# A change to a kernel

A Trainium2 kernel in Tile for eight cores. Each change is traced through the code before it is run; then its result is given, and at the end why.

## The inputs

From the reference program:

~~~python
kernel_name = 'mk_audio_tower_d1_tok_audfeat256_r4_5776eb'
~~~

The reference program's inputs, by name, type and shape, before any split over the cores:

~~~text
x: bfloat16 [8, 750, 64]
L0_tok_w_real: bfloat16 [64, 64, 16]
L0_tok_w_imag: bfloat16 [64, 64, 16]
L0_tok_phases: bfloat16 [16]
L0_attn_W_ih_0: bfloat16 [256, 64]
L0_attn_W_hh_0: bfloat16 [256, 256]
L0_attn_b_ih_0: bfloat16 [256]
L0_attn_b_hh_0: bfloat16 [256]
L0_attn_W_ih_1: bfloat16 [256, 256]
L0_attn_W_hh_1: bfloat16 [256, 256]
L0_attn_b_ih_1: bfloat16 [256]
L0_attn_b_hh_1: bfloat16 [256]
L0_attn_fc_w: bfloat16 [64, 256]
L0_attn_fc_b: bfloat16 [64]
L0_ffn_w1s: bfloat16 [255, 64]
L0_ffn_b1s: bfloat16 [255]
L0_ffn_w2s: bfloat16 [255, 64, 64]
L0_ffn_b2s: bfloat16 [255, 64]
~~~

## The kernel

This version passes the check below.

~~~python
import itertools
import concourse.bass as bass
import concourse.tile as tile
from concourse import mybir
from concourse.masks import make_identity
F32, BF, F16, I32 = mybir.dt.float32, mybir.dt.bfloat16, mybir.dt.float16, mybir.dt.int32
A = mybir.AluOpType
AF = mybir.ActivationFunctionType
AX = mybir.AxisListType
ET = mybir.EngineType
L, C, CP = 12, 62, 63
WARM = 14
TOL = 2.0 ** -9
NT = 6
PIECES = ((0, 2), (2, 4), (4, 5), (5, 6))
def input_shard_spec():
    return {"x": (("core_a", "core_b", "hbm"), None, None)}
def kernel(tc, ins, outs):
    nc = tc.nc
    out = outs[0]
    g = lambda n: ins["L0_" + n][tuple(slice(None) for _ in ins["L0_" + n].shape)]
    x = ins["x"][:, :, :]
    mm = nc.tensor.matmul
    with tc.sbuf_pool(name="const", bufs=1) as cp:
        T = lambda shape, dt, name: cp.tile(shape, dt, name=name)
        idb = T([128, 128], BF, "idb")
        idh = T([128, 128], F16, "idh")
        I2 = T([128, 64], F16, "I2")
        warm = T([128, 512], BF, "warm")
        xx = T([128, 832], BF, "xx")
        xe = T([128, 384], BF, "xe")
        xT = T([128, NT, 132], BF, "xT")
        ph = T([128, 16], BF, "ph")
        off = T([128, 1], F32, "off")
        w2 = T([128, 64, 16], BF, "w2")
        w2r = T([128, 16, 64], BF, "w2r")
        wT = T([128, 8, 128], F16, "wT")
        Wst = T([128, 3, 2, 256], BF, "Wst")
        WT = T([128, 3, 2, 256], BF, "WT")
        U0s = T([128, 2, 64], BF, "U0s")
        U0 = T([66, 256], BF, "U0")
        b1 = T([128, 256], BF, "b1")
        fcs = T([64, 256], BF, "fcs")
        fcT = T([128, 2, 64], BF, "fcT")
        fcb = T([128, 64], BF, "fcb")
        w1s = T([128, 2, 64], BF, "w1s")
        w1T = T([128, 256], BF, "w1T")
        fb1 = T([128, 2], BF, "fb1")
        pb1 = T([128, 2], F32, "pb1")
        nb1 = T([128, 1], F32, "nb1")
        fb2 = T([128, 2, 64], BF, "fb2")
        W2 = [T([128, 4 << e, 64], BF, f"W2_{e}") for e in range(5)]
        W2t = T([128, 4, 64], BF, "W2t")
        ones = T([128, 128], BF, "ones")
        onec = T([128, 1], BF, "onec")
        eps = T([128, 1], F32, "eps")
        Pm = T([128, 256], BF, "Pm")
        Jm = T([128, 127], BF, "Jm")
        Iq = T([128, 2, 256], BF, "Iq")
        Sel = T([128, 2, 35], BF, "Sel")
        cur = [T([128, 2, 64], F16, f"cur{i}") for i in range(2)]
        cur2 = [T([128, 2, 64], F16, f"curb{i}") for i in range(2)]
        h = T([128, NT, 64], F32, "h")
        h2 = T([128, NT, 64], F32, "h2")
        zT = T([66, NT, 128], F16, "zT")
        zT2 = T([66, NT, 128], F16, "zT2")
        H0 = T([128, L, 2, CP], F16, "H0")
        H1 = T([128, 2, NT, 128], F16, "H1")
        Esv = T([128, 2, 2, C], F16, "Esv")
        res = T([128, NT, 64], BF, "res")
        ev = [T([128, 8, (b - a) * 64], BF, f"ev{a}") for a, b in PIECES]
        flag = T([1, 1], I32, "flag")
        mv = T([128, NT, 2], F32, "mv")
        rs = T([128, NT], F32, "rs")
        nm = T([128, NT], F32, "nm")
        z2 = T([128, NT, 64], F32, "z2")
        zz = T([128, NT, 128], F16, "zz")
        zzT = T([128, NT, 128], F16, "zzT")
        ccT = T([128, NT, 128], BF, "ccT")
        ab = T([128, NT, 256], F32, "ab")
        gl = T([128, NT, 256], F32, "gl")
        zd = T([128, NT, 128], F16, "zd")
        PmR = T([128, 5, 128], BF, "PmR")
        GG = T([128, NT, 35], F32, "GG")
        GT = T([128, NT, 2, 128], BF, "GT")
        Ak = [T([128, 5, 128], F16, f"Ak{i}") for i in range(2)]
        Y = [T([128, 35, 64], BF, f"Y{i}") for i in range(2)]
        YU = [T([128, 8, 64], BF, f"YU{i}") for i in range(2)]
        nc.vector.memset(warm[:], 0.0)
        nc.vector.memset(off[0:64], 0.25)
        nc.vector.memset(off[64:128], 0.5)
        nc.vector.memset(xe[:], 0.0)
        nc.vector.memset(xT[:, :, 62:64], 0.0)
        nc.vector.memset(xT[:, :, 126:132], 0.0)
        nc.vector.memset(b1[:], 0.0)
        nc.vector.memset(fcb[:], 0.0)
        nc.vector.memset(fb1[:], 0.0)
        nc.vector.memset(w1s[:, 1, :], 0.0)
        nc.vector.memset(fb2[:, 1, :], 0.0)
        make_identity(nc, idb[:])
        xd = lambda o, dims: bass.AP(tensor=x.tensor, offset=o, ap=dims)
        row = lambda n: g(n).unsqueeze(0)
        load = nc.sync.dma_start
        load(out=ph[:], in_=g("tok_phases").partition_broadcast(128))
        load(out=w2[0:64], in_=g("tok_w_real"))
        load(out=w2[64:128], in_=g("tok_w_imag"))
        for b in range(2):
            load(out=xx[62 * b:62 * b + 62, :], in_=xd(64 * b, [[768, 62], [1, 832]]))
        for b in range(2):
            w = 384 - 64 * b
            load(out=xe[b:b + 1, 0:w], in_=xd((744 + b) * 64, [[w, 1], [1, w]]))
        load(out=U0s[:], in_=g("attn_W_ih_0").rearrange("(m p) k -> p m k", p=128))
        for i, n in enumerate(("W_hh_0", "W_ih_1", "W_hh_1")):
            load(out=Wst[:, i], in_=g("attn_" + n).rearrange("(m p) k -> p m k", p=128))
        load(out=U0[64:65, :], in_=row("attn_b_ih_0"))
        load(out=U0[65:66, :], in_=row("attn_b_hh_0"))
        load(out=b1[0:1, :], in_=row("attn_b_ih_1"))
        load(out=b1[1:2, :], in_=row("attn_b_hh_1"))
        load(out=fcs[:], in_=g("attn_fc_w")[:, :])
        load(out=fcb[0:1, :], in_=row("attn_fc_b"))
        load(out=w1s[:, 0], in_=g("ffn_w1s")[0:128, :])
        load(out=w1s[0:127, 1], in_=g("ffn_w1s")[128:255, :])
        load(out=fb1[:, 0:1], in_=g("ffn_b1s")[0:128].unsqueeze(1))
        load(out=fb1[0:127, 1:2], in_=g("ffn_b1s")[128:255].unsqueeze(1))
        w2s = g("ffn_w2s")
        for hh in range(2):
            pt = slice(64 * hh, 64 * hh + 64)
            for q, a, n in ((0, 0, 1), (1, 1 + hh, 1), (2, 3 + 2 * hh, 2)):
                load(out=W2t[pt, q:q + n], in_=w2s[a:a + n].rearrange("f d o -> d f o"))
        load(out=fb2[:, 0], in_=g("ffn_b2s")[0:128, :])
        load(out=fb2[0:127, 1], in_=g("ffn_b2s")[128:255, :])
        for e in range(5):
            n = 2 ** e
            base = 8 * n - 1
            for hh in range(2):
                v = w2s[base + hh * 4 * n:base + (hh + 1) * 4 * n].rearrange("f d o -> d f o")
                load(out=W2[e][hh * 64:hh * 64 + 64], in_=v)
        def constants():
            nc.gpsimd.memset(zT[64:66, :, :], 1.0)
            nc.gpsimd.memset(eps[:], 1e-5)
            nc.gpsimd.memset(ones[:], 1.0)
            nc.gpsimd.memset(H0[:, L - 1, :, 0:1], 0.0)
            nc.gpsimd.memset(H1[:].rearrange("p k i (b c) -> p (k i b) c", b=2)[:, :, 62:64], 0.0)
            nc.gpsimd.memset(onec[:], 1.0)
        def path_constants():
            nc.gpsimd.memset(Iq[:], 0.0)
            for q in range(2):
                nc.gpsimd.tensor_copy(Iq[:, q, 128 * q:128 * q + 128], idb[:])
            nc.gpsimd.memset(Pm[:, 0:1], 0.0)
            nc.gpsimd.memset(Pm[:, 255:256], -1.0)
            nc.gpsimd.tensor_tensor(Jm[:], idb[:, 0:127], idb[:, 127:128].to_broadcast([128, 127]), A.subtract)
            for lv in range(7):
                n = 2 ** lv
                ch = Pm[:, 2 * n - 1:4 * n - 1].rearrange("p (n s) -> p n s", s=2)
                par = Pm[:, n - 1:2 * n - 1]
                nc.gpsimd.tensor_tensor(ch[:, :, 0], par, idb[:, n - 1:2 * n - 1], A.subtract)
                nc.gpsimd.tensor_tensor(ch[:, :, 1], par, Jm[:, n - 1:2 * n - 1], A.add)
            for hh in range(2):
                half = slice(64 * hh, 64 * hh + 64)
                nc.gpsimd.tensor_copy(PmR[:, 0:4, half], Pm[:, 7 + 4 * hh:11 + 4 * hh].unsqueeze(2).to_broadcast([128, 4, 64]))
                nc.gpsimd.tensor_copy(PmR[:, 4:5, half], Pm[:, 1 + hh:2 + hh].unsqueeze(2).to_broadcast([128, 1, 64]))
        def newton_rstd(r, var, pool, w):
            v = pool.tile([128, w], F32, name="nv", tag=f"nw{w}", bufs=3)
            a = pool.tile([128, w], F32, name="na", tag=f"nb{w}", bufs=3)
            yield nc.vector.tensor_scalar(v[:], var, 1e-5, 0.5, A.add, A.mult)
            yield nc.vector.tensor_scalar(r.bitcast(I32), v[:].bitcast(I32), -0.5, 1593272584.0, A.mult, A.add)
            for c in (1.50087896, 1.50000057):
                yield nc.vector.tensor_tensor(a[:], r, r, A.mult)
                yield nc.vector.tensor_tensor(a[:], a[:], v[:], A.mult)
                yield nc.vector.scalar_tensor_tensor(r, a[:], c, r, A.subtract, A.mult)
        with tc.psum_pool(name="pre", bufs=2, reuse_waits="tile") as pre, tc.sbuf_pool(name="sp", bufs=1) as sp:
            ptile = lambda shape, dt, name: pre.tile(shape, dt, name=name, tag="pre", bufs=2)
            slot = lambda j: (j + 1) % NT
            p1 = tc.psum_pool(name="p1", bufs=1, reuse_waits="tile")
            pp = p1.__enter__()
            with tc.manual_schedule(engines={ET.PE, ET.Activation, ET.DVE, ET.Pool}):
                ttile = lambda shape, dt, name: pp.tile(shape, dt, name=name, tag="t", bufs=2)
                pw = [pp.tile([128, 4, 64], F32, name="pw", tag="pw", bufs=2) for _ in range(2)]
                phcs = {}
                pwm = ttile([128, 512], F32, "pwm")
                def dummy(n):
                    for _ in range(n):
                        mm(pwm[:], lhsT=warm[:, 0:128], rhs=warm[:], start=True, stop=True)
                dummy(8)
                INV, MAGIC = 0.15915494309189535, 12582912.0
                u = sp.tile([128, 16], F32, name="u")
                kf = sp.tile([128, 16], F32, name="kf")
                cs = sp.tile([128, 16], F32, name="cs")
                chl = sp.tile([128, 2, 16], F16, name="chl")
                Dg = sp.tile([128, 2, 16, 64], F16, name="Dg")
                nc.vector.tensor_copy(idh[:], idb[:])
                nc.vector.tensor_tensor(I2[:], idb[:, 0:64], idb[:, 64:128], A.add)
                nc.vector.tensor_scalar(u[:], ph[:], INV, off[:], A.mult, A.add)
                nc.vector.tensor_scalar(kf[:], u[:], MAGIC, MAGIC, A.add, A.subtract)
                nc.vector.tensor_sub(u[:], u[:], kf[:])
                nc.scalar.activation(cs[:], u[:], AF.Sin, scale=6.2831850)
                nc.scalar.preload_act_table(AF.Sqrt)
                for q in range(2):
                    nc.scalar.copy(w2r[:, 8 * q:8 * q + 8], w2[:, :, 8 * q:8 * q + 8].rearrange("p c k -> p k c"))
                def diag(eng, hl, q):
                    k = slice(8 * q, 8 * q + 8)
                    eng.tensor_tensor(Dg[:, hl, k], I2[:].unsqueeze(1).to_broadcast([128, 8, 64]),
                                      chl[:, hl, k].unsqueeze(2).to_broadcast([128, 8, 64]), A.mult)
                px = ttile([128, NT, 128], BF, "px")
                for r in range(NT):
                    nc.tensor.transpose(px[:, r, 0:124], xx[0:124, 128 * r:128 * r + 128], idb[0:124, 0:124])
                pe = ptile([128, 3, 128], BF, "pe")
                for r in range(3):
                    nc.tensor.transpose(pe[:, r], xe[:, 128 * r:128 * r + 128], idb[:])
                def xput(copy, r0, r1):
                    copy(xT[:, r0:r1, 0:128].rearrange("p r (b c) -> p r b c", b=2)[:, :, :, 0:62],
                         px[:, r0:r1, 0:124].rearrange("p r (b c) -> p r b c", b=2))
                nc.vector.tensor_copy(chl[:, 0], cs[:])
                nc.vector.tensor_sub(chl[:, 1], cs[:], chl[:, 0])
                diag(nc.gpsimd, 1, 1)
                diag(nc.vector, 0, 0)
                diag(nc.vector, 1, 0)
                diag(nc.vector, 0, 1)
                xput(nc.scalar.copy, 0, 3)
                xput(nc.vector.tensor_copy, 3, 6)
                nc.vector.tensor_copy(xT[:, 0:3, 0:128].rearrange("p r (b c) -> p r b c", b=2)[:, :, :, 62:63],
                                      pe[:, :, 0:2].unsqueeze(3))
                constants()
                def wtrans(i, copy=None):
                    pwt = ttile([128, 2, 256], BF, "pwt")
                    for k in range(2):
                        for m in range(2):
                            nc.tensor.transpose(pwt[:, k, m * 128:m * 128 + 128], Wst[:, i, m, k * 128:k * 128 + 128], idb[:])
                    if copy is None:
                        return lambda: nc.vector.tensor_copy(WT[:, i], pwt[:])
                    copy(WT[:, i], pwt[:])
                for q in range(2):
                    for t in range(2):
                        for m in range(4):
                            k = 8 * q + 2 * m + t
                            for hl in range(2):
                                mm(pw[q][64 * t:64 * t + 64, m], lhsT=w2r[:, k], rhs=Dg[:, hl, k],
                                   start=(m == 0 and hl == 0), stop=(hl == 1), skip_group_check=True)
                    ms = slice(4 * q, 4 * q + 4)
                    nc.scalar.copy(wT[:, ms, 0:64], pw[q][:])
                    nc.vector.tensor_sub(wT[:, ms, 64:128], pw[q][:], wT[:, ms, 0:64])
                pu = ptile([64, 256], BF, "pu")
                for m in range(2):
                    nc.tensor.transpose(pu[:, m * 128:m * 128 + 128], U0s[:, m], idb[:])
                nc.scalar.copy(U0[0:64, :], pu[:])
                wtrans(0, nc.scalar.copy)
                wtrans(1, nc.vector.tensor_copy)
                mv1 = sp.tile([128, NT, 2], F32, name="mv1")
                rs1 = sp.tile([128, NT], F32, name="rs1")
                st1 = sp.tile([128, NT, 6], F32, name="st1")
                xc = sp.tile([128, NT, 64], F32, name="xc")
                z1 = sp.tile([128, NT, 64], F16, name="z1")
                def conv(j, m0=0, m1=8):
                    v = slot(j)
                    if m0 == 0:
                        pool, tag = (pre, "pre") if v == 4 else (pp, "pw" if v == 1 else "phc")
                        phcs[v] = pool.tile([128, 64], F32, name="phc", tag=tag, bufs=2)
                    for m in range(m0, m1):
                        d, r = divmod(j + m, 6)
                        for hl in range(2):
                            mm(phcs[v][:], lhsT=xT[:, r, d:d + 128], rhs=wT[:, m, 64 * hl:64 * hl + 64],
                               start=(m == 0 and hl == 0), stop=(m == 7 and hl == 1))
                def bn(v):
                    yield nc.vector.bn_stats(out=st1[:, v], in_=phcs[v][:])
                    yield nc.vector.bn_aggr(out=mv1[:, v], in_=st1[:, v])
                def keep(v):
                    nc.vector.tensor_copy(h[:, v], phcs[v][:])
                def scale(v):
                    nc.vector.tensor_scalar(z1[:, v], h[:, v], mv1[:, v, 0:1], rs1[:, v:v + 1], A.subtract, A.mult)
                def root(v):
                    nc.scalar.activation(rs1[:, v:v + 1], mv1[:, v, 1:2], AF.Sqrt, bias=eps[:])
                def inverse(v):
                    nc.vector.reciprocal(rs1[:, v:v + 1], rs1[:, v:v + 1])
                def zput(a, b):
                    pz = ptile([64, 3, 128], F16, "pz")
                    for v in range(a, b):
                        nc.tensor.transpose(pz[:, v - a], z1[:, v], idh[:])
                    nc.vector.tensor_copy(zT[0:64, a:b, :], pz[:, 0:b - a])
                def newton(mvj, r, eng):
                    v = sp.tile([128, 1], F32, name="nv", tag="nv1", bufs=3)
                    a = sp.tile([128, 1], F32, name="na", tag="na1", bufs=3)
                    yield eng.tensor_scalar(v[:], mvj[:, 1:2], 1e-5, 0.5, A.add, A.mult)
                    yield eng.tensor_scalar(r.bitcast(I32), v[:].bitcast(I32), -0.5, 1593272584.0, A.mult, A.add)
                    for c in (1.50087896, 1.50000057):
                        yield eng.tensor_scalar(a[:], v[:], r, r, A.mult, A.mult)
                        yield eng.tensor_scalar(r, a[:], c, r, A.subtract, A.mult)
                def run(*gens):
                    gens = list(gens)
                    while gens:
                        gens = [x for x in gens if next(x, None) is not None]
                conv(5)
                conv(0)
                conv(1)
                run(bn(0))
                root(0)
                b1s, b2s = bn(1), bn(2)
                keep(0)
                run(b1s)
                root(1)
                nc.scalar.preload_act_table(AF.Gelu)
                inverse(0)
                keep(1)
                next(b2s)
                scale(0)
                inverse(1)
                next(b2s)
                scale(1)
                run(newton(mv1[:, 2], rs1[:, 2:3], nc.gpsimd))
                conv(2)
                copy2 = wtrans(2)
                zput(0, 1)
                conv(3, 0, 4)
                copy2()
                keep(2)
                n3 = itertools.chain(bn(3), newton_rstd(rs1[:, 3:4], mv1[:, 3, 1:2], sp, 1))
                run(itertools.islice(n3, 2))
                keep(3)
            def fc_weights():
                pf = ptile([128, 2, 64], BF, "pf")
                for k in range(2):
                    nc.tensor.transpose(pf[:, k], fcs[:, k * 128:k * 128 + 128], idb[0:64, 0:64])
                nc.vector.tensor_copy(fcT[:], pf[:])
            def w1_weights():
                p1 = ptile([64, 256], BF, "p1t")
                for m in range(2):
                    nc.tensor.transpose(p1[:, m * 128:m * 128 + 128], w1s[:, m], idb[:])
                nc.vector.tensor_copy(w1T[0:64, :], p1[:])
                nc.vector.tensor_copy(w1T[64:128, :], p1[:])
            def late_weights():
                nc.vector.memset(nb1[:], -3.0e38)
                nc.vector.tensor_copy(pb1[:], fb1[:])
                nc.vector.tensor_scalar(nb1[0:127], fb1[0:127, 0:1], -1.0, None, A.mult)
                for q in range(2):
                    for b, a, w in ((1, 1, 1), (2, 3, 2)):
                        nc.vector.tensor_tensor(Sel[:, q, b:b + w], Iq[:, q, a:a + w], Iq[:, q, a + w:a + 2 * w], A.add)
                    nc.vector.tensor_copy(Sel[:, q, 0:1], Iq[:, q, 0:1])
                    for e in range(5):
                        w = 2 ** e
                        with nc.allow_low_precision("sums of zeros and a one"):
                            nc.vector.tensor_reduce(Sel[:, q, 3 + w:3 + 2 * w], Iq[:, q, 8 * w - 1:16 * w - 1].rearrange("p (m q) -> p q m", q=w),
                                                    AX.X, A.add)
            def zv(l):
                return zT[:, slot(l // 2), 64 * (l % 2):64 * (l % 2) + C]
            def h1(l, k=slice(None)):
                if l < 0:
                    return H1[:, k, NT - 1, 63:63 + C]
                return H1[:, k, l // 2, 64 * (l % 2):64 * (l % 2) + C]
            def h0(l, k):
                return H0[:, l, k, 1:1 + C] if l >= 0 else H0[:, L - 1, k, 0:C]
            class Steps:
                def __init__(self, pool):
                    self.pool, self.p0, self.p1 = pool, {}, {}
                def u0(self, i, l, last=False):
                    ps = self.p0[i] = self.pool.tile([128, 2, C], F32, name="ps0", tag="t", bufs=2)
                    for m in range(2):
                        mm(ps[:, m], lhsT=U0[:, m * 128:m * 128 + 128], rhs=zv(l), start=(m == 0), stop=(last and m == 1), skip_group_check=True)
                def hh0(self, i, l):
                    for k in range(2):
                        for m in range(2):
                            mm(self.p0[i][:, m], lhsT=WT[:, 0, k, m * 128:m * 128 + 128], rhs=h0(l - 1, k), start=False, stop=(k == 1), skip_group_check=True)
                def tanh0(self, i, l):
                    nc.scalar.activation(H0[:, l, :, 1:1 + C], self.p0.pop(i)[:], AF.Tanh)
                def b1(self, i):
                    ps = self.p1[i] = self.pool.tile([128, 2, C], F32, name="ps1", tag="pw", bufs=2)
                    for m in range(2):
                        mm(ps[:, m], lhsT=b1[:, m * 128:m * 128 + 128], rhs=ones[:, 0:C], start=(m == 0), stop=False, skip_group_check=True)
                def ih1(self, i, l, last=False):
                    for k in range(2):
                        for m in range(2):
                            mm(self.p1[i][:, m], lhsT=WT[:, 1, k, m * 128:m * 128 + 128], rhs=h0(l, k), start=False, stop=(last and k == 1), skip_group_check=True)
                def hh1(self, i, l):
                    for k in range(2):
                        for m in range(2):
                            mm(self.p1[i][:, m], lhsT=WT[:, 2, k, m * 128:m * 128 + 128], rhs=h1(l - 1, k), start=False, stop=(k == 1), skip_group_check=True)
                def tanh1(self, i, l):
                    nc.scalar.activation(h1(l), self.p1.pop(i)[:], AF.Tanh)
            def fc(j):
                po = ptile([128, 64], F32, "po")
                for k in range(2):
                    mm(po[:], lhsT=H1[:, k, j], rhs=fcT[:, k], start=(k == 0), stop=False)
                mm(po[:], lhsT=ones[:], rhs=fcb[:], start=False, stop=True)
                yield nc.vector.tensor_add(h2[:, j], h[:, slot(j)], po[:])
                st = sp.tile([128, 6], F32, name="bnst", tag="bnst", bufs=6)
                yield nc.vector.bn_stats(out=st[:], in_=h2[:, j])
                yield nc.vector.bn_aggr(out=mv[:, j], in_=st[:])
            def normal(j):
                for dst in (zz[:, j, 0:64], z2[:, j]):
                    yield nc.vector.tensor_scalar(dst, h2[:, j], mv[:, j, 0:1], rs[:, j:j + 1], A.subtract, A.mult)
                yield low(j) or True
            def touch(pool, weights):
                pw = pool.tile([1, 4], F32, name="touch", tag="phc", bufs=2)
                for w in weights:
                    mm(pw[:], lhsT=onec[:], rhs=w[:, 0:4, 0], start=True, stop=True)
            def batch(a, b):
                v, w, r = sp.tile([128, b - a], F32, name="bv"), sp.tile([128, b - a], F32, name="bw"), rs[:, a:b]
                p = nc.gpsimd
                p.tensor_scalar(v[:], mv[:, a:b, 1], 1e-5, 0.5, A.add, A.mult)
                p.tensor_scalar(r.bitcast(I32), v[:].bitcast(I32), -0.5, 1593272584.0, A.mult, A.add)
                for c in (1.50087896, 1.50000057):
                    p.tensor_tensor(w[:], r, r, A.mult)
                    p.tensor_tensor(w[:], w[:], v[:], A.mult)
                    p.tensor_scalar(w[:], w[:], c, None, A.subtract)
                    p.tensor_tensor(r, w[:], r, A.mult)
                p.tensor_scalar(w[:], r, -1.0, None, A.mult)
                p.tensor_tensor(nm[:, a:b], mv[:, a:b, 0], w[:], A.mult)
            def shift(j, eng):
                eng.tensor_scalar(nm[:, j:j + 1], mv[:, j, 0:1], rs[:, j:j + 1], -1.0, A.mult, A.mult)
            def normal_act(j):
                for dst in (zz[:, j, 0:64], z2[:, j]):
                    nc.scalar.activation(dst, h2[:, j], AF.Identity, bias=nm[:, j:j + 1], scale=rs[:, j:j + 1])
            def low(j):
                nc.vector.tensor_sub(zz[:, j, 64:128], z2[:, j], zz[:, j, 0:64])
            def ztr(j, eng=nc.scalar.copy):
                pz = ptile([128, 128], F16, "pz2")
                nc.tensor.transpose(pz[:], zz[:, j], idh[:])
                eng(zzT[:, j], pz[:])
                for hh in range(2):
                    eng(zd[64 * hh:64 * hh + 64, j], pz[0:64])
            def score(j):
                pS = ptile([128, 2, 128], F32, "pS")
                for q in range(2):
                    mm(pS[:, q], lhsT=w1T[:, 128 * q:128 * q + 128], rhs=zzT[:, j], start=(q == 0), stop=(q == 1), skip_group_check=True)
                nc.vector.tensor_scalar(ccT[:, j], pS[:, 0], nb1[:], None, A.is_gt)
                return pS
            def magnitude(j, pS, q):
                nc.scalar.activation(ab[:, j, 128 * q:128 * q + 128], pS[:, q], AF.Abs, bias=pb1[:, q:q + 1])
            def gelu(j):
                nc.scalar.activation(gl[:, j], ab[:, j], AF.Gelu)
            def scored(j):
                pS = score(j)
                for q in range(2):
                    magnitude(j, pS, q)
                gelu(j)
            def masked(j, a, b, pool, tag="pa"):
                pa = pool.tile([128, 4, 128], F32, name="pa", tag=tag, bufs=2)
                for s in range(a, b):
                    mm(pa[:, s - a], lhsT=PmR[:, s], rhs=ccT[:, j], start=(s == a), stop=(s == b - 1), skip_group_check=True)
                nc.vector.scalar_tensor_tensor(Ak[j % 2][:, a:b], pa[:, 0:b - a], -0.5,
                                               zd[:, j].unsqueeze(1).to_broadcast([128, b - a, 128]), A.is_gt, A.mult)
            def onpath(j):
                pq = ptile([128, 2, 128], F32, "pq")
                for q in range(2):
                    mm(pq[:, q], lhsT=Pm[:, 128 * q:128 * q + 128], rhs=ccT[:, j], start=(q == 0), stop=(q == 1), skip_group_check=True)
                return pq
            def gated(j, pq):
                nc.vector.scalar_tensor_tensor(GT[:, j].rearrange("p q t -> p (q t)"), pq[:].rearrange("p q t -> p (q t)"), -0.5, gl[:, j],
                                               A.is_gt, A.mult)
            def gates(j):
                pgg = ptile([128, 35], F32, "pgg")
                for q in range(2):
                    mm(pgg[:], lhsT=GT[:, j, q], rhs=Sel[:, q], start=(q == 0), stop=(q == 1))
                nc.scalar.copy(GG[:, j], pgg[:])
            def ysum(j, py):
                for q in range(2):
                    mm(py[:, j], lhsT=GT[:, j, q], rhs=fb2[:, q], start=(j == 0 and q == 0), stop=False, skip_group_check=True)
                for src, n in ((YU[j % 2], 4 if j < NT - 1 else 8), (Y[j % 2][:, 19:35], 0 if j < NT - 1 else 16)):
                    for q in range(n):
                        mm(py[:, j], lhsT=idb[:], rhs=src[:, q], start=False, stop=False, skip_group_check=True)
                nc.vector.tensor_add(res[:, j], h2[:, j], py[:, j])
            class Experts:
                def __init__(self, j, pool, fill):
                    self.j, self.pool, self.fill, self.pt = j, pool, fill, None
                def bank(self):
                    return self.pool.tile([128, 8, 64], F32, name="pt", tag="pt", bufs=3)
                def slip(self, k):
                    for fn in self.fill.get(k, ()):
                        fn()
                def gate(self, pt, q0, w):
                    j = self.j
                    nc.vector.tensor_tensor(Y[j % 2][:, q0:q0 + w], pt[:, 0:w], GG[:, j, q0:q0 + w].unsqueeze(2).to_broadcast([128, w, 64]), A.mult)
                def upper(self):
                    Aj = Ak[self.j % 2]
                    self.top, self.mid = self.bank(), self.bank()
                    mm(self.top[:, 0:4], lhsT=Aj[:, 4], rhs=W2t[:], start=True, stop=True)
                    self.slip(0)
                    for s in range(4):
                        for e in range(3):
                            n = 1 << e
                            mm(self.mid[:, n - 1:2 * n - 1], lhsT=Aj[:, s], rhs=W2[e][:, s * n:(s + 1) * n],
                               start=(s == 0 and e == 0), stop=(s == 3), skip_group_check=True)
                        if s == 2:
                            self.slip(1)
                            if self.j:
                                self.gate(self.top, 0, 4)
                def leaves(self, a, b, pt=None):
                    Yj, Uj, Aj = Y[self.j % 2], YU[self.j % 2], Ak[self.j % 2]
                    for u in range(a, b):
                        v, s = divmod(u, 4)
                        if s == 0:
                            self.pt = self.bank() if pt is None or v < 2 else pt
                        if v == 2 and self.j == NT - 1:
                            if s == 0:
                                for e0, e1 in ((0, 6), (6, 8)):
                                    pt = self.pt if e0 == 0 else self.bank()
                                    for k in range(4):
                                        mm(pt[:, 0:e1 - e0], lhsT=Aj[:, k], rhs=W2[4][:, 16 * k + 8 + e0:16 * k + 8 + e1], start=(k == 0), stop=(k == 3),
                                           skip_group_check=True)
                                        if e0 == 0:
                                            self.slip(9 + k)
                                    self.gate(pt, 27 + e0, e1 - e0)
                            continue
                        rhs = W2[3][:, s * 8:s * 8 + 8] if v == 0 else W2[4][:, 16 * s + 8 * v - 8:16 * s + 8 * v]
                        mm(self.pt[:], lhsT=Aj[:, s], rhs=rhs, start=(s == 0), stop=(s == 3), skip_group_check=True)
                        if u == 0:
                            self.slip(2)
                            if not self.j:
                                self.gate(self.top, 0, 4)
                            self.gate(self.mid, 4, 7)
                        if u == 1:
                            self.slip(3)
                        if 3 <= u < 11:
                            self.slip(u + 1)
                        if s < 3:
                            continue
                        self.gate(self.pt, 11 + 8 * v, 8)
                        if v == 0:
                            nc.gpsimd.tensor_tensor(Uj[:], Yj[:, 0:8], Yj[:, 11:19], A.add)
                            nc.gpsimd.tensor_tensor(Uj[:, 0:3], Uj[:, 0:3], Yj[:, 8:11], A.add)
                        if v == 1 and self.j < NT - 1:
                            nc.gpsimd.tensor_tensor(Uj[:], Uj[:], Yj[:, 19:27], A.add)
                        if v == 2:
                            nc.gpsimd.tensor_tensor(Uj[:], Uj[:], Yj[:, 27:35], A.add)
                            nc.gpsimd.tensor_tensor(Uj[:, 0:4], Uj[:, 0:4], Uj[:, 4:8], A.add)
                            self.slip(12)
            with tc.manual_schedule(engines={ET.PE, ET.Activation, ET.DVE, ET.Pool}):
                n = L + WARM
                ls = [(-WARM + i) % L for i in range(n)]
                st = Steps(pp)
                st.u0(0, ls[0], last=True)
                for i in range(n + 1):
                    if i < n:
                        l = ls[i]
                        if i > 0:
                            st.hh0(i, l)
                        st.tanh0(i, l)
                        if l == L - 1 and WARM - L <= i < n - 1:
                            nc.vector.tensor_copy(Esv[:, 0], H0[:, L - 1, :, 1:1 + C])
                    if i > 0:
                        l = ls[i - 1]
                        st.ih1(i - 1, l, last=(i == 1))
                        if i == WARM + 3:
                            run(fc(0))
                            run(newton(mv[:, 0], rs[:, 0:1], nc.vector))
                            run(normal(0))
                        if i > 1:
                            st.hh1(i - 1, l)
                        st.tanh1(i - 1, l)
                        if l == L - 1 and WARM - L <= i - 1 < n - 1:
                            nc.vector.tensor_copy(Esv[:, 1], h1(L - 1))
                    if i == 0:
                        zput(1, 2)
                        conv(3, 4, 8)
                        run(itertools.islice(n3, 3), bn(4))
                        scale(2)
                        run(newton(mv1[:, 4], rs1[:, 4:5], nc.gpsimd))
                        path_constants()
                        keep(4)
                    if 0 < i < 5:
                        conv(4, 2 * i - 2, 2 * i)
                    if i == 1:
                        run(itertools.islice(n3, 3))
                    if i == 2:
                        zput(2, 3)
                        run(n3)
                        scale(3)
                    if i == 4:
                        zput(3, 4)
                        n5 = itertools.chain(bn(5), newton_rstd(rs1[:, 5:6], mv1[:, 5, 1:2], sp, 1))
                        run(itertools.islice(n5, 2))
                        keep(5)
                        run(itertools.islice(n5, 2))
                        scale(4)
                    if i == 5:
                        run(itertools.islice(n5, 3))
                    if i == 6:
                        zput(4, 5)
                        run(n5)
                        scale(5)
                    if i == 8:
                        zput(5, 6)
                    if i == 9:
                        fc_weights()
                    if i == 14:
                        w1_weights()
                    if i + 1 < n:
                        st.u0(i + 1, ls[i + 1])
                    if i < n:
                        st.b1(i)
                    if i == 10:
                        late_weights()
                    k = i - (WARM + 3)
                    if k == 2:
                        run(fc(1))
                        n1 = newton_rstd(rs[:, 1:2], mv[:, 1, 1:2], sp, 1)
                    if k == 4:
                        run(fc(2))
                    if k == 5:
                        ztr(0, nc.vector.tensor_copy)
                        run(itertools.islice(n1, 3))
                    if k == 6:
                        pS = score(0)
                        run(itertools.islice(n1, 3))
                        run(fc(3))
                    if k == 7:
                        magnitude(0, pS, 0)
                        masked(0, 4, 5, pp, "phc")
                        run(n1)
                        masked(0, 0, 4, pp, "phc")
                        shift(1, nc.vector)
                    if k == 8:
                        magnitude(0, pS, 1)
                        gelu(0)
                    if i in (15, 16):
                        touch(pp, [W2t] if i == 15 else W2[0:2])
                pq = onpath(0)
                gated(0, pq)
                normal_act(1)
                low(1)
                run(fc(4))
                D = sp.tile([128, 2, 2, C], F32, name="D")
                dm = sp.tile([128, 1], F32, name="dm")
                di = sp.tile([128, 1], BF, name="di")
                ends = (H0[:, L - 1, :, 1:1 + C], h1(L - 1))
                nc.gpsimd.tensor_sub(D[:, 0], ends[0], Esv[:, 0])
                nc.gpsimd.tensor_sub(D[:, 1], ends[1], Esv[:, 1])
                def spread():
                    nc.vector.tensor_reduce(dm[:], D[:].rearrange("p a b c -> p (a b c)"), AX.X, A.max, apply_absolute_value=True)
                    nc.vector.tensor_scalar(di[:], dm[:], TOL, None, A.is_gt)
                def verdict():
                    pd = ptile([1, 1], F32, "pd")
                    mm(pd[:], lhsT=di[:], rhs=onec[:], start=True, stop=True)
                    nc.vector.tensor_copy(flag[:], pd[:])
                p1.__exit__(None, None, None)
                with tc.psum_pool(name="p4", bufs=1, reuse_waits="tile") as pp:
                    py = pp.tile([128, NT, 64], F32, name="py")
                    def filling(j):
                        f = {k: [] for k in range(13)}
                        add = lambda k, fn, *args: f[k].append(lambda: fn(*args))
                        if j + 1 < NT:
                            add(1, scored, j + 1)
                            add(3, masked, j + 1, 4, 5, pp)
                            add(3, masked, j + 1, 0, 4, pp)
                            f[4].append(lambda: gated(j + 1, onpath(j + 1)))
                            add(8, gates, j + 1)
                        if j + 2 < NT:
                            add(7, normal_act, j + 2)
                            add(8, low, j + 2)
                            add(11, ztr, j + 2)
                        if j > 0:
                            add(10, ysum, j - 1, py)
                        return f
                    def first(again=False):
                        f = {k: [] for k in range(13)}
                        add = lambda k, fn, *args: f[k].append(lambda: fn(*args))
                        add(1, gates, 0)
                        add(2, ztr, 1)
                        add(4, scored, 1)
                        if not again:
                            add(3, spread)
                        add(6, masked, 1, 4, 5, pp)
                        add(6, masked, 1, 0, 4, pp)
                        f[7].append(lambda: gated(1, onpath(1)))
                        add(7, normal_act, 2)
                        if not again:
                            add(5, verdict)
                        add(8, low, 2)
                        f[0].append(lambda: run(fc(5)))
                        add(0, batch, 2, 6)
                        add(12, gates, 1)
                        add(12, ztr, 2)
                        t = Experts(0, pp, f)
                        t.upper()
                        return t
                    t0 = first()
                    t0.leaves(0, 10)
                    bad = nc.values_load(flag[:], min_val=0, max_val=128)
                    with tc.If(bad > 0):
                        nc.vector.tensor_copy(cur[0][:, :, 1:63], H0[:, L - 1, :, 0:C])
                        nc.vector.tensor_copy(cur[1][:, :, 1:63], h1(-1))
                        nc.vector.tensor_copy(zT2[:, 0:5], zT[:, 1:6])
                        nc.vector.tensor_copy(zT2[:, 5:6], zT[:, 0:1])
                        with tc.For_i(0, C, 1):
                            with tc.For_i(0, L, 1) as l:
                                ps = [ptile([128, 2, C], F32, f"ps{i}") for i in range(2)]
                                zl = zT2[:].rearrange("p i t -> p (i t)")[:, bass.ds(l * 64, C)]
                                for i in range(2):
                                    for m in range(2):
                                        mw = slice(m * 128, m * 128 + 128)
                                        if i == 0:
                                            mm(ps[0][:, m], lhsT=U0[:, mw], rhs=zl, start=(m == 0), stop=False, skip_group_check=True)
                                        else:
                                            mm(ps[1][:, m], lhsT=b1[:, mw], rhs=ones[:, 0:C], start=(m == 0), stop=False, skip_group_check=True)
                                        for w, r in (((0, 0),), ((1, 0), (2, 1)))[i]:
                                            for k in range(2):
                                                mm(ps[i][:, m], lhsT=WT[:, w, k, mw], rhs=cur[r][:, k, 1:63], start=False,
                                                   stop=(k == 1 and w != 1), skip_group_check=True)
                                    nc.scalar.activation(cur[i][:, :, 1:63], ps[i][:], AF.Tanh)
                                nc.vector.tensor_copy(H1[:].rearrange("p k i t -> p k (i t)")[:, :, bass.ds(l * 64, C)], cur[1][:, :, 1:63])
                            for i in range(2):
                                nc.vector.tensor_copy(cur2[i][:, :, 1:62], cur[i][:, :, 1:62])
                                nc.vector.tensor_copy(cur[i][:, :, 2:63], cur2[i][:, :, 1:62])
                                nc.vector.memset(cur[i][:, :, 1:2], 0.0)
                        for j in range(2):
                            run(fc(j))
                            run(newton(mv[:, j], rs[:, j:j + 1], nc.vector))
                            run(normal(j))
                        ztr(0)
                        for j in range(2, 5):
                            run(fc(j))
                        scored(0)
                        masked(0, 4, 5, pp)
                        masked(0, 0, 4, pp)
                        gated(0, onpath(0))
                        first(True).leaves(0, 10, t0.pt)
                    t0.leaves(10, 12)
                    for j in range(1, NT):
                        t = Experts(j, pp, filling(j))
                        t.upper()
                        t.leaves(0, 12)
                    ysum(NT - 1, py)
            with tc.collective(replica_groups=[list(range(8))], shared_outs=[e[:] for e in ev], sems=len(PIECES)) as c:
                for i, (a, b) in enumerate(PIECES):
                    inc = c.remote_dma_broadcast_einops(ev[i][:], res[:, a:b].rearrange("p j o -> p (j o)"), remote_sem=c.sems[i],
                                                        repeat="R p f -> S p R f")
                    c.wait_inc(c.sems[i], inc, acquire=[ev[i][:]])
            for i, (a, b) in enumerate(PIECES):
                for j in range(a, b):
                    for bb in range(2):
                        w = C if 2 * j + bb < 3 else C - 1
                        dst = bass.AP(tensor=out[:, :, :].tensor, offset=(2 * j + bb) * 64, ap=[[768, w], [735 * 64, 8], [1, 64]])
                        eng = nc.scalar if i == len(PIECES) - 1 and bb else nc.sync
                        eng.dma_start(out=dst, in_=ev[i][64 * bb:64 * bb + w, :, 64 * (j - a):64 * (j - a) + 64])
~~~

## The check

Each version is built for the chip and then run in the instruction-level simulator with its race detector on. The run must end, and the outputs must be finite and agree with the reference within bounds. A version can fail by a data race, a semaphore race, a deadlock, NaN or inf, wrong values, a read of memory that it has not written, or a refusal by the build. The simulator fills memory that was never written with NaN and refuses most reads of bytes that still belong to an earlier tile. Tile gives a tile its slot at its first write; tiles of one tag take their slots in the order in which the code first writes them, while other ready work may be reordered; a deadlock over slots is found when the kernel is built.

## Change 1, to the kernel above

~~~diff
--- before.py
+++ after.py
@@ -403,8 +403,6 @@
                     p.tensor_tensor(r, w[:], r, A.mult)
                 p.tensor_scalar(w[:], r, -1.0, None, A.mult)
                 p.tensor_tensor(nm[:, a:b], mv[:, a:b, 0], w[:], A.mult)
-            def shift(j, eng):
-                eng.tensor_scalar(nm[:, j:j + 1], mv[:, j, 0:1], rs[:, j:j + 1], -1.0, A.mult, A.mult)
             def normal_act(j):
                 for dst in (zz[:, j, 0:64], z2[:, j]):
                     nc.scalar.activation(dst, h2[:, j], AF.Identity, bias=nm[:, j:j + 1], scale=rs[:, j:j + 1])
@@ -539,9 +537,8 @@
                         l = ls[i - 1]
                         st.ih1(i - 1, l, last=(i == 1))
                         if i == WARM + 3:
-                            run(fc(0))
-                            run(newton(mv[:, 0], rs[:, 0:1], nc.vector))
-                            run(normal(0))
+                            c0, c1 = (itertools.chain(fc(j), newton(mv[:, j], rs[:, j:j + 1], nc.vector), normal(j)) for j in range(2))
+                            run(itertools.islice(c0, 5))
                         if i > 1:
                             st.hh1(i - 1, l)
                         st.tanh1(i - 1, l)
@@ -590,23 +587,17 @@
                         late_weights()
                     k = i - (WARM + 3)
                     if k == 2:
-                        run(fc(1))
-                        n1 = newton_rstd(rs[:, 1:2], mv[:, 1, 1:2], sp, 1)
-                    if k == 4:
-                        run(fc(2))
+                        run(c0, itertools.islice(c1, 7))
                     if k == 5:
                         ztr(0, nc.vector.tensor_copy)
-                        run(itertools.islice(n1, 3))
+                        run(itertools.islice(c1, 2))
                     if k == 6:
+                        run(c1, fc(2))
                         pS = score(0)
-                        run(itertools.islice(n1, 3))
-                        run(fc(3))
                     if k == 7:
                         magnitude(0, pS, 0)
                         masked(0, 4, 5, pp, "phc")
-                        run(n1)
                         masked(0, 0, 4, pp, "phc")
-                        shift(1, nc.vector)
                     if k == 8:
                         magnitude(0, pS, 1)
                         gelu(0)
@@ -614,9 +605,7 @@
                         touch(pp, [W2t] if i == 15 else W2[0:2])
                 pq = onpath(0)
                 gated(0, pq)
-                normal_act(1)
-                low(1)
-                run(fc(4))
+                run(fc(3), fc(4))
                 D = sp.tile([128, 2, 2, C], F32, name="D")
                 dm = sp.tile([128, 1], F32, name="dm")
                 di = sp.tile([128, 1], BF, name="di")
@@ -653,19 +642,19 @@
                         f = {k: [] for k in range(13)}
                         add = lambda k, fn, *args: f[k].append(lambda: fn(*args))
                         add(1, gates, 0)
-                        add(2, ztr, 1)
-                        add(4, scored, 1)
+                        add(0, ztr, 1)
+                        add(2, scored, 1)
                         if not again:
                             add(3, spread)
-                        add(6, masked, 1, 4, 5, pp)
-                        add(6, masked, 1, 0, 4, pp)
-                        f[7].append(lambda: gated(1, onpath(1)))
+                        add(4, masked, 1, 4, 5, pp)
+                        add(4, masked, 1, 0, 4, pp)
+                        f[6].append(lambda: gated(1, onpath(1)))
                         add(7, normal_act, 2)
                         if not again:
                             add(5, verdict)
                         add(8, low, 2)
-                        f[0].append(lambda: run(fc(5)))
-                        add(0, batch, 2, 6)
+                        f[1].append(lambda: run(fc(5)))
+                        add(1, batch, 2, 6)
                         add(12, gates, 1)
                         add(12, ztr, 2)
                         t = Experts(0, pp, f)
~~~

### Trace

1. The diff, hunk by hunk.
   - `shift` is deleted; it wrote `nm[:, j]`.
   - At i = 17 the three `run` calls for tile 0 become chains `c0`, `c1` (fc, newton, normal), of which 5 steps of `c0` run. They touch `h2`, `mv`, `rs`, `zz`, `z2`, and tags "pre", "bnst", "nv1", "na1".
   - At k = 2, 5, 6, 7 the chains continue, `fc(2)` moves to k = 6, and `fc(3)` and the `shift` call leave the loop.
   - After the loop, `normal_act(1)` and `low(1)` go and `run(fc(3), fc(4))` comes in.
   - In `first`, `ztr(1)` moves from slip 2 to 0, `scored(1)` from 4 to 2, `masked(1)` from 6 to 4, `gated(1)` from 7 to 6, and `fc(5)` and `batch` from 0 to 1. These use PSUM tags "pre" and "pa", interleaved with "pt".

2. Are the chain counts right? `fc` yields 3, `newton` yields 2 + 4 = 6, `normal` yields 3, so 12 in all. `c0` takes 5 at i = 17 and the last 7 at i = 19. `c1` takes 7 at i = 19, 2 at i = 22 (total 9, newton complete) and 3 at i = 23. `islice` stops without drawing an extra item. The `j` in the generator expression is passed as an argument when each chain is made, so each chain keeps its own j.

3. Does H1 exist when each fc reads it? `ls[i] = (-14 + i) % 12`, so the last pass is i = 14..25. `fc(1)` needs l = 2, 3, whose `tanh1` calls are emitted at i = 17 and 18; it starts at i = 19. `fc(2)` needs l = 4, 5, emitted at i = 19 and 20; it runs at i = 23. `fc(3)` and `fc(4)` follow the loop, which ends at i = 26. All reads follow their writes.

4. Who now writes what `shift` and `normal_act(1)` wrote? `normal(1)` writes `zz[:, 1, 0:64]`, `z2[:, 1]` and, through `low(j)`, `zz[:, 1, 64:128]`, all by i = 23. `ztr(1)` reads `zz[:, 1]` later. `nm[:, 1]` has no reader left: `normal_act` is called only with 2 or more, and `batch(2, 6)` writes those columns at slip 1, before slip 7. In the retry branch, `normal(j)` for j in 0, 1 also fills `zz`.

5. Small tags: "nv1" and "na1" have 3 slots. Calls before the branch are for `mv1` 2, `mv1` 4, `c0`, `c1`. The fourth reuses the finished first. On "pre" (2 slots) the late order is `pz2`, po2, pS, pq, po3, po4. po3 waits for `magnitude(0, pS, 1)`, emitted at k = 8, and po4 waits for `gated(0, pq)`, emitted just before. No cycle there.

6. The main `first()` on "pt" (3 slots): `top` and `mid` take two, and the leaf bank v = 0 takes the third at u = 0. That matmul waits for nothing unfreed. PE then runs `score(1)` from slip 2, DVE writes `ccT[:, 1]`, then come `gate(self.top, 0, 4)` and `gate(self.mid, 4, 7)`. Bank v = 1 at u = 4 reuses the slot of `top`, and v = 2 at u = 8 reuses that of `mid`. `masked(1)` at slip 4 has `ccT` and `zd`; `gated(1)` at slip 6 has `gl`. This part closes.

7. The retry branch: `first(True).leaves(0, 10, t0.pt)`. How many "pt" tiles are live? `t0.leaves(0, 10)` stopped after u = 9, with v = 2 partly accumulated in `t0.pt`. `t0.leaves(10, 12)` writes and gates that tile after the branch, so its slot stays held throughout. The tiles v = 0 and v = 1 of `t0` were gated at u = 3 and u = 7, so two slots are free on entry. The new `upper()` does `self.top, self.mid = self.bank(), self.bank()` and writes both. That makes three live: `t0.pt`, `top`, `mid`.

8. Next, `leaves` at u = 0: since v = 0, `self.pt = self.bank() if pt is None or v < 2 else pt` requests a new bank, a fourth tile on three slots. Its first write is `mm(self.pt[:], lhsT=Aj[:, s], ...)`. It needs `top` or `mid` released. For j = 0 the `if self.j:` gate in `upper` is skipped, so the gates that release them are the ones after `self.slip(2)` in the u = 0 block.

9. Before the change, was this order satisfiable? Slip 2 held `ztr(1)`, which puts a transpose on PE and three `nc.scalar.copy` on ACT, nothing on DVE. The DVE queue could reach `gate(self.top, 0, 4)` with only the `top` matmul and `GG[:, 0]` needed, both ahead of the u = 0 matmul on PE. The gate released `top` and the matmul went on.

10. After the change, slip 2 holds `scored(1)`. `score` issues `mm(pS[:, q], lhsT=w1T[...], rhs=zzT[:, j], ...)` on PE and `nc.vector.tensor_scalar(ccT[:, j], pS[:, 0], nb1[:], None, A.is_gt)` on DVE. In code order:
    - PE: u = 0 leaf matmul, then the score matmuls.
    - DVE: `ccT` compare, then `gate(top)`, then `gate(mid)`.

    The leaf matmul waits for a release by `gate(top)` or `gate(mid)`. Both are behind the `ccT` compare on DVE. The compare reads `pS`, written by the score matmuls behind the leaf matmul on PE. That is a closed cycle.

11. Could reordering break the cycle? All of this sits inside `with tc.manual_schedule(engines={ET.PE, ET.Activation, ET.DVE, ET.Pool})`, which names both PE and DVE, so the two engines should keep code order. The definition of that context is not printed. At run time the Trainium skill's PSUM page states that VectorE is a strict FIFO and that matmuls start and complete in program order, so the queues do not rescue it either.

12. Could another slot serve? `pt=t0.pt` is used only for v = 2, so v = 0 cannot take it. The eight PSUM banks are spent: "pre" 2, `py` 1, "pt" 3, "pa" 2. Whether the branch would be taken does not matter, since slots are assigned when the kernel is built.

13. Remaining places: slip 1 now holds `gates(0)`, `fc(5)` and `batch`, all emitted before the u = 0 matmul. Their PE work is ahead of it, so they add nothing to the cycle. `verdict` at slip 5 still follows `spread` at slip 3, and `values_load(flag)` follows both. For j ≥ 1 the `top` gate is issued in `upper`, before u = 0.

14. Weighing: the chains, counts and moved reads hold. The one fault is the retry branch, where moving `scored(1)` to slip 2 puts a DVE instruction that needs later PE work ahead of the gate that frees the leaf bank. It does not depend on timing. The forecast is a deadlock over "pt" slots, found at build; the remaining doubt is how strictly the manual schedule keeps order.

Verdict before the run: it deadlocks (chance of passing: 8 in 100).

### Result

The version deadlocked.

~~~text
concourse.bass_interp.DeadlockException: Deadlock detected!
Tile pt_1504 (needed by I-1505, InstMatmult from kernel.py::501) is waiting for a slot of tag 'pt' (without tag= or offset=, a tile's tag is its name) of pool 'p4' (bufs=3); all of that tag's slots are held by pt_1298, pt_1458, pt_1459.
If the tiles on a line above must be live at the same time, raise bufs= for their tag or give some of them another tag.
Core 0, ins I-1507, InstMatmult from kernel.py::420 deadlocked waiting for instruction I-1505, InstMatmult from kernel.py::501 to start in instruction I-1507
Core 0, ins I-1508, InstMatmult from kernel.py::420 deadlocked waiting for instruction I-1507, InstMatmult from kernel.py::420 to start in instruction I-1508
Core 0, ins I-1509, InstTensorScalarPtr from kernel.py::421 deadlocked waiting for instruction I-1507, InstMatmult from kernel.py::420 to complete in instruction I-1509
Core 0, ins I-1509, InstTensorScalarPtr from kernel.py::421 deadlocked waiting for instruction I-1508, InstMatmult from kernel.py::420 to complete in instruction I-1509
Core 0, ins I-1510, InstActivation from kernel.py::424 deadlocked waiting for instruction I-1509, InstTensorScalarPtr from kernel.py::421 to complete in instruction I-1510
Core 0, ins I-1510, InstActivation from kernel.py::424 deadlocked waiting for instruction I-1508, InstMatmult from kernel.py::420 to complete in instruction I-1510
Core 0, ins I-1511, InstActivation from kernel.py::424 deadlocked waiting for instruction I-1508, InstMatmult from kernel.py::420 to complete in instruction I-1511
Core 0, ins I-1511, InstActivation from kernel.py::424 deadlocked waiting for instruction I-1510, InstActivation from kernel.py::424 to start in instruction I-1511
Core 0, ins I-1512, InstActivation from kernel.py::426 deadlocked waiting for instruction I-1511, InstActivation from kernel.py::424 to complete in instruction I-1512
Core 0, ins I-1512, InstActivation from kernel.py::426 deadlocked
~~~

## Trying a fix

Steps 7 to 10 found this. I-1505 is the leaf matmul wanting pt_1504; pt_1298 is `t0.pt`, pt_1458 and pt_1459 are `top` and `mid`; I-1507 and I-1508 are the score matmuls, I-1509 the compare. The repair puts `gate(self.top, 0, 4)` before `slip(2)`.

~~~diff
--- before.py
+++ after.py
@@ -501,7 +501,7 @@
                         mm(self.pt[:], lhsT=Aj[:, s], rhs=rhs, start=(s == 0), stop=(s == 3), skip_group_check=True)
                         if u == 0:
-                            self.slip(2)
                             if not self.j:
                                 self.gate(self.top, 0, 4)
+                            self.slip(2)
                             self.gate(self.mid, 4, 7)
                         if u == 1:
~~~

The gate of `top` needs only the top matmul and `GG[:, 0]`, both ahead of the leaf matmul, so one slot frees before the compare is reached. Bank v = 1 then takes the slot of `mid`, whose gate follows a compare that can now finish. Slip 2 is empty for j of 1 or more, and no tile or slot is added. The remaining risk is a second fault hidden by the build stop, in the rearranged chains or "pre" tiles. Chance of passing: 88 in 100.

The patched version passed the check.

The pass confirms that the patch cures the fault: the `top` slot is freed ahead of the `ccT` compare. It does not show a chip run, since the patched version was not run on one. `scored(1)` stays in slip 2; given up is only the compare's place ahead of the `top` gate on DVE. Moving `scored(1)` to slip 3 would also put it behind both gates, untested and at the cost of part of the change.

## Why change 1 failed

The deciding rule comes from the code and the message: inside `manual_schedule` an engine that it names keeps code order, so at least one gate that can release a slot for the waiting matmul must not stand behind work that follows that matmul. The patch frees `top` in this way and leaves the gate of `mid` behind the compare.

The passing kernel had the same four "pt" tiles in the retry branch, but its slip 2 held `ztr(1)`, which gives DVE nothing, so the `top` gate could run.

On a chip. The build stops while the instructions are being ordered, so no program exists and nothing reaches a chip.

The trace in hindsight. The forecast was right, and by the real cause. Steps 7, 8 and 10 decided it.

Step 1 is false in "At k = 2, 5, 6, 7 the chains continue": `run(c1, fc(2))` at k = 6 ends `c1`, and at k = 7 the change only removes `run(n1)` and the `shift` call.

Step 11 rested on a context whose definition is not printed. The message bears it out for PE, where a score matmul waits for the leaf matmul to start. For DVE the deadlock agrees with code order, and so does the pass of the patched version, which moves only the `top` gate ahead of slip 2.

Step 12's bank count holds: 2 + 1 + 3 + 2 = 8. The pass shows no second fault behind the first.

To carry over. When work is moved to an earlier point in a manually ordered stream, check every caller, a retry branch with one slot already held included: when no slot is free, at least one instruction that frees one must not stand, on its engine, behind work that depends on the instruction waiting for the slot or on what follows it.
